# A change to a kernel

A Trainium2 kernel in Tile. Each change is traced through the code before it is run; then its result is given, and at the end why.

## The inputs

The reference program's inputs, by name, type and shape:

~~~text
x: float32 [8, 48, 48, 192]
L0_conv_in_proj_w: float32 [768, 192]
L0_conv_conv_w: float32 [384, 1, 3, 3]
L0_conv_conv_b: float32 [384]
L0_conv_x_proj_w: float32 [4, 44, 384]
L0_conv_dt_w: float32 [4, 384, 12]
L0_conv_dt_bias: float32 [4, 384]
L0_conv_A_logs: float32 [1536, 16]
L0_conv_Ds: float32 [1536]
L0_conv_ln_w: float32 [384]
L0_conv_ln_b: float32 [384]
L0_conv_out_proj_w: float32 [192, 384]
L1_conv_in_proj_w: float32 [4, 768, 192]
L1_conv_conv_w: float32 [4, 384, 1, 3]
L1_conv_conv_b: float32 [4, 384]
L1_conv_x_proj_w: float32 [4, 44, 384]
L1_conv_dt_proj_w: float32 [4, 384, 12]
L1_conv_dt_proj_b: float32 [4, 384]
L1_conv_A_log: float32 [4, 384, 16]
L1_conv_D_skip: float32 [4, 384]
L1_conv_out_proj_w: float32 [4, 192, 384]
~~~

## The kernel

This version passes the check below.

~~~python
from contextlib import ExitStack
import numpy as np
import concourse.bass as bass
import concourse.tile as tile
from concourse import mybir
from concourse.masks import make_identity
from concourse._compat import with_exitstack
F32 = mybir.dt.float32
AF = mybir.ActivationFunctionType
ALU = mybir.AluOpType
PSUM = bass.MemoryType.PSUM
DRAM = bass.MemoryType.DRAM
NIMG = 8
S = 48
L = S * S
C = 192
CP = 96
NM = 2
DI = 384
P = 128
NJ = 3
N = 16
R = 12
E = R + 2 * N
RT = 8
T = RT * S
NC = L // T
TB = T // P
NS = 2
NSEG = N * NJ
MID = (10, 26)
GROUP = 6
DIRECT = ((3, 9, 13), (2, 6, 10, 14))
EVERY = (8, 5)
def mirrored(ap):
    (pstep, pnum), (step, num) = ap.ap
    return bass.AP(ap.tensor, ap.offset + (num - 1) * step, [(pstep, pnum), (-step, num)])
def rows(ap):
    return ap.rearrange("p (a b) -> p a b", b=S)
class Common:
    def __init__(self, ctx, tc):
        self.tc, self.nc = tc, tc.nc
        nc = self.nc
        self.const = ctx.enter_context(tc.tile_pool(name="const", bufs=1))
        self.ps_y = ctx.enter_context(tc.tile_pool(name="ps_y", bufs=1, space=PSUM))
        self.ps_b = ctx.enter_context(tc.tile_pool(name="ps_b", bufs=3, space=PSUM))
        self.ps_w = ctx.enter_context(tc.tile_pool(name="ps_w", bufs=1, space=PSUM))
        self.dram = ctx.enter_context(tc.tile_pool(name="dram", bufs=1, space=DRAM))
        self.bcd = ctx.enter_context(tc.tile_pool(name="bcd", bufs=3, space=DRAM))
        self.later = []
        self.free = [0, 1]
        self.ident = self.const.tile([P, P], F32, name="ident")
        make_identity(nc, self.ident)
        self.gmat = self.const.tile([CP, CP], F32, name="gmat")
        nc.gpsimd.memset(self.gmat, 1.0 / GROUP)
        g3 = self.gmat.rearrange("p (g c) -> p g c", c=GROUP)
        ng = CP // GROUP
        nc.gpsimd.affine_select(
            out=g3, in_=g3, compare_op=ALU.is_ge, fill=0.0,
            base=0, pattern=[[-GROUP, ng], [0, GROUP]], channel_multiplier=1,
        )
        nc.gpsimd.affine_select(
            out=g3, in_=g3, compare_op=ALU.is_ge, fill=0.0,
            base=GROUP - 1, pattern=[[GROUP, ng], [0, GROUP]], channel_multiplier=-1,
        )
    def bank(self, name):
        while not self.free:
            yield None
        k = self.free.pop(0)
        return self.ps_w.tile([P, 512], F32, tag=f"wk{k}", name=name), k
    def give(self, k):
        self.free.append(k)
    def negative_exp(self, a):
        self.nc.scalar.activation(a, a, AF.Exp)
        self.nc.vector.tensor_scalar(a, a, -1.0, None, ALU.mult)
    def diagonals(self, out, w):
        for i in range(w.shape[1]):
            self.nc.vector.tensor_scalar(out[:, i, :], self.ident, w[:, i : i + 1], None, ALU.mult)
    def group_norm(self, pool, st, scale, shift, eps):
        nc = self.nc
        mv = pool.tile([CP, NM, 2], F32, tag="gn_mv", name="gn_mv", bufs=2)
        for m in range(NM):
            nc.vector.bn_aggr(mv[:, m, :], st[:, m].rearrange("p c s -> p (c s)"))
        mean = pool.tile([CP, NM], F32, tag="gn_mean", name="gn_mean", bufs=2)
        ps, k = yield from self.bank("gn_ps")
        nc.tensor.matmul(ps[:CP, :NM], self.gmat, mv[:, :, 0], start=True, stop=True)
        yield 1, 2
        nc.vector.tensor_copy(mean, ps[:CP, :NM])
        d = pool.tile([CP, NM], F32, tag="gn_d", name="gn_d", bufs=2)
        nc.vector.tensor_tensor(d, mv[:, :, 0], mean, ALU.subtract)
        nc.vector.tensor_tensor(d, d, d, ALU.mult)
        nc.vector.tensor_tensor(d, d, mv[:, :, 1], ALU.add)
        yield 0, 2
        nc.tensor.matmul(ps[:CP, 2 * NM : 3 * NM], self.gmat, d, start=True, stop=True)
        yield 1, 2
        nc.vector.tensor_scalar(scale, ps[:CP, 2 * NM : 3 * NM], eps, None, ALU.add)
        self.give(k)
        nc.scalar.activation(scale, scale, AF.Sqrt)
        yield 0, 2
        nc.vector.reciprocal(scale, scale)
        nc.vector.scalar_tensor_tensor(shift, mean, -1.0, scale, ALU.mult, ALU.mult)
        yield 0, 1
    def project(self, pool, pair):
        nc = self.nc
        dt = pool.tile([P, 2, NJ, T], F32, tag="dt", name="dt", bufs=2)
        bc = self.bcd.tile([2, N, T], F32, tag="bc", name="bc")
        bt = pool.tile([P, 2, TB, E], F32, tag="bt", name="bt", bufs=2)
        for i, item in enumerate(pair):
            wts = item["wts"]
            ps, k = yield from self.bank("xd_ps")
            psv = rows(ps[:E, :T])
            for j in range(NJ):
                nc.tensor.matmul(
                    psv, wts["xp"][:, j, :], item["u"](j), start=(j == 0), stop=(j == NJ - 1)
                )
                yield 1, j // (NJ - 1)
            xd = pool.tile([E, T], F32, tag="xd", name="xd", bufs=1)
            nc.scalar.copy(xd, ps[:E, :T])
            self.give(k)
            nc.sync.dma_start(bc[i], xd[R + N : E, :])
            yield 0, 2
            ps, k = yield from self.bank("bt_ps")
            for b in range(TB):
                nc.tensor.transpose(
                    ps[:, b * E : (b + 1) * E], xd[:, b * P : (b + 1) * P], self.ident[:E, :E]
                )
            yield 0.5, 1
            nc.scalar.copy(bt[:, i].rearrange("p b e -> p (b e)"), ps[:, : TB * E])
            self.give(k)
            for j in range(NJ):
                ps, k = yield from self.bank("dt_ps")
                nc.tensor.matmul(
                    ps[:, :T], wts["dtw"][:, j * P : (j + 1) * P], xd[:R, :], start=True, stop=True
                )
                yield 0.7, 1
                nc.vector.tensor_scalar(
                    dt[:, i, j, :], ps[:, :T], wts["dtb"][:, j : j + 1], None, ALU.add
                )
                self.give(k)
            item.update(bt=bt[:, i], bc=bc[i])
        yield 0, 1
        nc.scalar.activation(dt, dt, AF.Softplus)
        for i, item in enumerate(pair):
            item["dt"] = dt[:, i]
    def product(self, pool, item, j):
        if j == 0:
            item["du"] = pool.tile([P, NJ, T], F32, tag="du", name="du", bufs=2)
        self.nc.gpsimd.tensor_tensor(
            rows(item["du"][:, j, :]), rows(item["dt"][:, j, :]), item["u"](j), ALU.mult
        )
        item["multiplied"] = j == NJ - 1
    def turned(self, pool, item):
        nc, du = self.nc, item["du"]
        dtu = pool.tile([P, TB, DI], F32, tag="dtu", name="dtu", bufs=2)
        for b in range(TB):
            ps, k = yield from self.bank("du_ps")
            for j in range(NJ):
                nc.tensor.transpose(
                    ps[:, j * P : (j + 1) * P], du[:, j, b * P : (b + 1) * P], self.ident
                )
            yield 0.5, 1
            nc.scalar.copy(dtu[:, b, :], ps[:, :DI])
            self.give(k)
        item["dtu"] = dtu
    def spread(self, pool, bc, n):
        t = pool.tile([P, 2, T], F32, tag="cc", name="cc", bufs=3)
        row = bc[n : n + 2, :]
        src = bass.AP(row.tensor, row.offset, [(0, P), (1, 2 * T)])
        self.nc.sync.dma_start(t.rearrange("p n t -> p (n t)"), src)
        return t
    def stream(self, pool, items, direct, every, begin, decay, scan, finish, rate):
        nc = self.nc
        total = len(items) * NSEG
        das, bts, ccs, bps, hs = {}, {}, {}, {}, {}
        work = self.later
        state = dict(credit=0.0)
        def advance(s, until=None):
            state["credit"] = min(state["credit"] + rate, 2 * rate)
            tried = set()
            while "dt" not in until if until else state["credit"] > 0:
                able = [w for w in work if (until or w[1] <= s) and id(w) not in tried]
                if not able:
                    return
                w = min(able, key=lambda w: w[0])
                try:
                    did = next(w[2])
                except StopIteration:
                    work.remove(w)
                    continue
                if did is None:
                    tried.add(id(w))
                    continue
                tried.clear()
                state["credit"] -= did[0]
                w[1] = s + did[1]
        def decays(s):
            i, r = divmod(s, NSEG)
            n, j = divmod(r, NJ)
            item = items[i]
            if s % NS == 0:
                das[s // NS] = decay()
            a, views = das[s // NS]
            dst, src = views(a[:, s % NS, :], item["dt"][:, j, :])
            nc.scalar.activation(dst, src, AF.Exp, scale=item["A"][:, j, n : n + 1])
        def fetch(s):
            i, r = divmod(s, NSEG)
            if r % (2 * NJ) == 0:
                ccs[i, r // (2 * NJ)] = self.spread(pool, items[i]["bc"], r // NJ)
        tiles = [(n, b) for n in range(N) if n not in direct for b in range(TB)]
        def weigh(s):
            i, r = divmod(s, NSEG)
            item = items[i]
            p, r = divmod(r, 2 * NJ)
            todo = [(n, b) for n in (2 * p, 2 * p + 1) if n not in direct for b in range(TB)]
            if r >= len(todo):
                return
            n, b = todo[r]
            if b == 0:
                bts[i, n] = pool.tile([P, TB, DI], F32, tag="bT", name="bT", bufs=3)
            to, of, by = bts[i, n][:, b, :], item["dtu"][:, b, :], item["bt"][:, b, R + n : R + n + 1]
            if tiles.index((n, b)) % every == every - 1:
                nc.gpsimd.tensor_tensor(to, of, by.to_broadcast((P, DI)), ALU.mult)
            else:
                nc.scalar.activation(to, of, AF.Copy, scale=by)
        def place(s):
            i, r = divmod(s, NSEG)
            n, j = divmod(r, NJ)
            item = items[i]
            bps[s] = ps = self.ps_b.tile([P, 512], F32, tag="b", name="b")
            for b in range(TB):
                if n in direct:
                    of = item["bt"][:, b, R + n : R + n + 1].to_broadcast((P, P))
                else:
                    of = bts[i, n][:, b, j * P : (j + 1) * P]
                nc.tensor.transpose(ps[:, b * P : (b + 1) * P], of, self.ident)
        def multiply(s):
            i, r = divmod(s, NSEG)
            n, j = divmod(r, NJ)
            if n in direct:
                b = bps[s][:, :T]
                nc.vector.tensor_tensor(b, b, items[i]["du"][:, j, :], ALU.mult)
        def gather(f):
            i, r = divmod(f * NS, NSEG)
            p, r = divmod(r // NS, NJ)
            cc, h = ccs[i, p], hs[f]
            c = cc if r == 1 else cc[:, r // 2, :].unsqueeze(1).to_broadcast((P, NS, T))
            nc.gpsimd.tensor_tensor(h, h, c, ALU.mult)
        def add(s):
            i, r = divmod(s, NSEG)
            n, j = divmod(r, NJ)
            item = items[i]
            if r == 0:
                item["sum"] = [
                    self.ps_y.tile([P, 512], F32, tag=f"y{b}", name="y") for b in range(TB)
                ]
            h = hs[s // NS]
            for b in range(TB):
                nc.tensor.matmul(
                    item["sum"][b][:, j * P : (j + 1) * P], h[:, s % NS, b * P : (b + 1) * P],
                    self.ident, is_transpose=True, skip_group_check=True,
                    start=(n == 0 and j == 0), stop=(n == N - 1 and j == NJ - 1),
                )
            if s % NS == NS - 1:
                del hs[s // NS]
        def leave(item):
            yt = pool.tile([P, TB, DI], F32, tag="yt", name="yt", bufs=1)
            for b in range(TB):
                nc.scalar.copy(yt[:, b, :], item["sum"][b][:, :DI])
            def y(j):
                ps, k = yield from self.bank("yb_ps")
                for b in range(TB):
                    nc.tensor.transpose(
                        ps[:, b * P : (b + 1) * P], yt[:, b, j * P : (j + 1) * P], self.ident
                    )
                yield 0.5, 1
                return ps[:, :T], k
            item["y"] = y
            return finish(item)
        def prepare(p):
            yield from begin(p)
            yield from self.project(pool, items[2 * p : 2 * p + 2])
        DECAY, WEIGH, FETCH, PLACE, ADD = 4, 8, 10, 2, 5
        for _ in prepare(0):
            pass
        for j in range(NJ):
            self.product(pool, items[0], j)
        for _ in self.turned(pool, items[0]):
            pass
        adds = []
        for s in range(-FETCH, total + ADD + 2):
            i, r = divmod(s, NSEG)
            if 0 <= s < total and i + 1 < len(items):
                if r == ADD + 2 and i % 2 == 0 and i + 2 < len(items):
                    work.append([s + NSEG + MID[1] - ADD - 6, s, prepare(i // 2 + 1)])
                at, odd = divmod(r - MID[i % 2], 2)
                if 0 <= at < NJ and not odd:
                    advance(s, items[i + 1])
                    self.product(pool, items[i + 1], at)
                elif at == NJ and not odd:
                    work.append([(i + 1) * NSEG - WEIGH - 1, s, self.turned(pool, items[i + 1])])
            if 0 <= s + FETCH < total:
                fetch(s + FETCH)
            if 0 <= s + WEIGH < total:
                weigh(s + WEIGH)
            if 0 <= s + DECAY < total:
                decays(s + DECAY)
            if 0 <= s + PLACE < total:
                place(s + PLACE)
            if 0 <= s < total:
                if r % NS == 0:
                    hs[s // NS] = pool.tile([P, NS, T], F32, tag="h", name="h", bufs=4)
                multiply(s)
                scan(items[i], r, hs[s // NS], das[s // NS][0], bps.pop(s))
                if r % NS == NS - 1:
                    das.pop(s // NS)
            if s > 0 and s % NS == 0 and s <= total:
                gather(s // NS - 1)
            if s >= 0:
                advance(s)
            if 0 <= s - ADD < total:
                adds.append(s - ADD)
            if i == 0 or not ADD <= r < ADD + 2:
                for at in adds[:2]:
                    add(at)
                del adds[:2]
            if r == ADD - 1 and i > 0:
                work.append([s + NSEG // 2, s + 1, leave(items[i - 1])])
        while work:
            s += 1
            advance(s)
@with_exitstack
def layer0(ctx, cm, x, x2, w, norm):
    tc, nc = cm.tc, cm.nc
    wp = ctx.enter_context(tc.tile_pool(name="l0_w", bufs=1))
    pool = ctx.enter_context(tc.tile_pool(name="l0_p", bufs=2))
    def load(name):
        t = wp.tile(list(w[name].shape), F32, name=f"l0_{name}")
        nc.scalar.dma_start(t, w[name])
        return t
    win, cw, cb, xp, dtw, dtb = [load(n) for n in ("in", "conv_w", "conv_b", "xp", "dtw", "dtb")]
    A, D, lnw, lnb, wout = [load(n) for n in ("A", "D", "ln_w", "ln_b", "out")]
    cm.negative_exp(A)
    diag = wp.tile([P, NJ * 9, P], F32, name="l0_diag")
    cm.diagonals(diag, cw.rearrange("p j k -> p (j k)"))
    dsum = wp.tile([P, NJ], F32, name="l0_dsum")
    nc.vector.tensor_tensor(dsum, D[:, 0, :], D[:, 1, :], ALU.add)
    nc.vector.tensor_tensor(dsum, dsum, D[:, 2, :], ALU.add)
    nc.vector.tensor_tensor(dsum, dsum, D[:, 3, :], ALU.add)
    ones = wp.tile([P, P], F32, name="l0_ones")
    nc.gpsimd.memset(ones, 1.0 / DI)
    eps = wp.tile([P, 1], F32, name="l0_eps")
    nc.gpsimd.memset(eps, 1e-6)
    pad = wp.tile([P, S + 2, S + 2], F32, name="pad")
    nc.gpsimd.memset(pad, 0.0)
    u = wp.tile([P, NJ, L], F32, name="u")
    acc = wp.tile([P, NJ, L], F32, name="acc")
    carry = wp.tile([P, N * NJ], F32, name="carry")
    vs = [cm.dram.tile([P, NJ, L], F32, name=f"v{b}") for b in range(NIMG)]
    def piece(b, c):
        xc = pool.tile([CP, NM, T], F32, tag="xc", name="xc", bufs=4)
        nc.sync.dma_start(xc, x[b][:, :, c * T : (c + 1) * T])
        return xc
    def normed(xc, gn, out=None):
        out = xc if out is None else out
        for m in range(NM):
            nc.scalar.activation(
                out[:, m, :], xc[:, m, :], AF.Identity,
                scale=gn[:, 0, m : m + 1], bias=gn[:, 1, m : m + 1],
            )
    gns, done = {}, set()
    def prologue(b):
        gn = gns[b] = pool.tile([CP, 2, NM], F32, tag="gn", name="gn", bufs=3)
        st = pool.tile([CP, NM, NC, 6], F32, tag="gn_st", name="gn_st", bufs=1)
        nxt = piece(b, 0)
        for c in range(NC):
            xc, nxt = nxt, piece(b, c + 1) if c + 1 < NC else None
            yield 0, 4
            for m in range(NM):
                nc.vector.bn_stats(st[:, m, c, :], xc[:, m, :])
        yield from cm.group_norm(pool, st, gn[:, 0], gn[:, 1], 1e-5)
        for j in range(NJ):
            nxt = piece(b, 0)
            for c in range(NC):
                xc, nxt = nxt, piece(b, c + 1) if c + 1 < NC else None
                normed(xc, gn)
                yield 0, 2
                ps, k = yield from cm.bank("xi_ps")
                for m in range(NM):
                    nc.tensor.matmul(
                        ps[:, :T], win[:, m, j * P : (j + 1) * P], xc[:, m, :],
                        start=(m == 0), stop=(m == NM - 1),
                    )
                    yield 1, m
                nc.vector.tensor_copy(
                    pad[:, 1 + c * RT : 1 + (c + 1) * RT, 1 : S + 1], rows(ps[:, :T])
                )
                cm.give(k)
            yield 0, 2
            for c in range(NC):
                ps, k = yield from cm.bank("cv_ps")
                for t in range(9):
                    ky, kx = divmod(t, 3)
                    nc.tensor.matmul(
                        rows(ps[:, :T]), diag[:, j * 9 + t, :],
                        pad[:, c * RT + ky : (c + 1) * RT + ky, kx : kx + S],
                        start=(t == 0), stop=(t == 8),
                    )
                    yield 1, t // 8
                v = pool.tile([P, T], F32, tag="v", name="v", bufs=2)
                nc.scalar.activation(v, ps[:, :T], AF.Identity, bias=cb[:, j : j + 1])
                cm.give(k)
                nc.sync.dma_start(vs[b][:, j, c * T : (c + 1) * T], v)
        done.add(b)
    def enter(b, part):
        q = slice(part * L // 3, (part + 1) * L // 3)
        if part == 0:
            assert b in done
            for i in range(3):
                qi = slice(i * L // 3, (i + 1) * L // 3)
                nc.sync.dma_start(u[:, :, qi], vs[b][:, :, qi])
            yield 0, 8
        nc.scalar.activation(u[:, :, q], u[:, :, q], AF.Silu)
        yield 0, 4
    def tail(b, c):
        cs = slice(c * T, (c + 1) * T)
        a = acc[:, :, cs]
        gn = gns[b]
        xr = piece(b, c)
        ps, k = yield from cm.bank("mu_ps")
        for j in range(NJ):
            nc.tensor.matmul(ps[:, :T], ones, a[:, j, :], start=(j == 0), stop=(j == NJ - 1))
            yield 1, j // (NJ - 1)
        nc.vector.tensor_tensor(
            a, a, ps[:, :T].unsqueeze(1).to_broadcast((P, NJ, T)), ALU.subtract
        )
        cm.give(k)
        yield 0, 1
        sq = pool.tile([P, NJ, T], F32, tag="z", name="sq", bufs=1)
        nc.scalar.activation(sq, a, AF.Square)
        xc = pool.tile([CP, NM, T], F32, tag="xc", name="xn", bufs=4)
        normed(xr, gn, xc)
        yield 0, 2
        ps, k = yield from cm.bank("var_ps")
        for j in range(NJ):
            nc.tensor.matmul(ps[:, :T], ones, sq[:, j, :], start=(j == 0), stop=(j == NJ - 1))
            yield 1, j // (NJ - 1)
        rs = sq[:, 0, :]
        nc.scalar.activation(rs, ps[:, :T], AF.Ln, bias=eps)
        cm.give(k)
        nc.scalar.activation(rs, rs, AF.Exp, scale=-0.5)
        yield 0, 2
        nc.vector.tensor_tensor(a, a, rs.unsqueeze(1).to_broadcast((P, NJ, T)), ALU.mult)
        yield 0, 1
        z = pool.tile([P, NJ, T], F32, tag="z", name="z", bufs=1)
        for j in range(NJ):
            ps, k = yield from cm.bank("z_ps")
            for m in range(NM):
                nc.tensor.matmul(
                    ps[:, :T], win[:, m, DI + j * P : DI + (j + 1) * P], xc[:, m, :],
                    start=(m == 0), stop=(m == NM - 1),
                )
                yield 1, m
            nc.scalar.copy(z[:, j, :], ps[:, :T])
            cm.give(k)
            nc.scalar.activation(
                a[:, j, :], a[:, j, :], AF.Identity,
                bias=lnb[:, j : j + 1], scale=lnw[:, j : j + 1],
            )
        yield 0, 1
        nc.scalar.activation(z, z, AF.Silu)
        yield 0, 2
        for j in range(NJ):
            nc.gpsimd.tensor_tensor(a[:, j, :], a[:, j, :], z[:, j, :], ALU.mult)
            yield 0, 2
        if c == 0:
            gns[b, 1] = pool.tile([CP, NM, NC, 6], F32, tag="x2_st", name="x2_st", bufs=1)
        st = gns[b, 1]
        for m in range(NM):
            ps, k = yield from cm.bank("o_ps")
            for j in range(NJ):
                nc.tensor.matmul(
                    ps[:CP, :T], wout[:, j, m * CP : (m + 1) * CP], a[:, j, :],
                    start=(j == 0), stop=(j == NJ - 1),
                )
                yield 1, j // (NJ - 1)
            nc.vector.tensor_tensor(xr[:, m, :], xr[:, m, :], ps[:CP, :T], ALU.add)
            cm.give(k)
            nc.vector.bn_stats(st[:, m, c, :], xr[:, m, :])
        nc.sync.dma_start(x2[b][:, :, cs], xr)
        if c == NC - 1:
            yield from cm.group_norm(pool, st, norm[:, b, 0], norm[:, b, 1], 1e-5)
        done.add((b, c))
    def seen(t, j, k, c):
        order = "p (h w) -> p h w" if k % 2 == 0 else "p (h w) -> p w h"
        return t[:, j, :].rearrange(order, w=S)[:, c * RT : (c + 1) * RT, :]
    items = []
    for b in range(NIMG):
        for k in range(4):
            rev = k >= 2
            order = range(NC - 1, -1, -1) if rev else range(NC)
            for n, c in enumerate(order):
                items.append(dict(
                    b=b, k=k, c=c, reverse=rev, start=(n == 0), last=(n == NC - 1), A=A[:, k],
                    wts=dict(xp=xp[:, k], dtw=dtw[:, k, :], dtb=dtb[:, k, :]),
                    u=lambda j, k=k, c=c: seen(u, j, k, c),
                ))
    per = 4 * NC
    def begin(p):
        b, i = divmod(2 * p, per)
        if i < NC:
            while p > 0 and not items[2 * p - 1].get("multiplied"):
                yield None
            yield from enter(b, i // 2)
    def decay():
        return pool.tile([P, NS, T], F32, tag="a", name="a", bufs=4), lambda a, dt: (a, dt)
    def scan(item, at, h, a, b):
        order = mirrored if item["reverse"] else (lambda v: v)
        if item["start"] and at == 0:
            nc.gpsimd.memset(carry, 0.0)
        s = at % NS
        nc.vector.tensor_tensor_scan(
            order(h[:, s, :]), order(a[:, s, :]), order(b[:, :T]),
            carry[:, at : at + 1], ALU.mult, ALU.add,
        )
        if s == NS - 1 and not item["last"]:
            nc.gpsimd.tensor_copy(
                carry[:, at + 1 - NS : at + 1], h[:, :, 0 if item["reverse"] else T - 1]
            )
    def finish(item):
        b, k, c, y = item["b"], item["k"], item["c"], item["y"]
        for j in range(NJ):
            yj, bank = yield from y(j)
            yj = rows(yj)
            a = seen(acc, j, k, c)
            if k == 0:
                nc.vector.scalar_tensor_tensor(
                    a, seen(u, j, k, c), dsum[:, j : j + 1], yj, ALU.mult, ALU.add
                )
            else:
                nc.vector.tensor_tensor(a, a, yj, ALU.add)
            cm.give(bank)
    tails = {}
    def closing(item):
        b, k, c = item["b"], item["k"], item["c"]
        if k == 0 and b > 0:
            while (b - 1, c) not in done:
                yield next(tails[b - 1], (0, 0))
        yield from finish(item)
        if k == 3 and item["last"]:
            tails[b] = meanwhile(b)
            cm.later.append([1e9, 0, tails[b]])
    def meanwhile(b):
        for c in range(NC):
            yield from tail(b, c)
        if b + 2 < NIMG:
            yield from prologue(b + 2)
    for _ in prologue(0):
        pass
    if NIMG > 1:
        cm.later.append([1e9, 0, prologue(1)])
    cm.stream(pool, items, DIRECT[0], EVERY[0], begin, decay, scan, closing, 0.6)
@with_exitstack
def layer1_stage(ctx, cm, stage, src, x2, dst, w, norm):
    tc, nc = cm.tc, cm.nc
    wp = ctx.enter_context(tc.tile_pool(name=f"s{stage}_w", bufs=1))
    pool = ctx.enter_context(tc.tile_pool(name=f"s{stage}_p", bufs=2))
    def load(name):
        v = w[name]
        v = v[:, 2 * stage : 2 * stage + 2]
        t = wp.tile(list(v.shape), F32, name=f"s{stage}_{name}")
        nc.scalar.dma_start(t, v)
        return t
    cb, xp, dtw, dtb = [load(n) for n in ("conv_b", "xp", "dtw", "dtb")]
    A, D, wout = [load(n) for n in ("A", "D", "out")]
    cm.negative_exp(A)
    K = 3
    taps = wp.tile([CP, 2, K, NM, DI], F32, name=f"s{stage}_taps")
    winz = wp.tile([CP, 2, NM, DI], F32, name=f"s{stage}_winz")
    cw = pool.tile([CP, 2, K, DI], F32, tag="uz", name="cw", bufs=2)
    v = w["conv_w"][:, 2 * stage : 2 * stage + 2]
    nc.scalar.dma_start(
        cw.rearrange("p d k e -> p (d k e)"), bass.AP(v.tensor, v.offset, [(0, CP), (1, 2 * K * DI)])
    )
    wx = pool.tile([CP, 2, NM, DI], F32, tag="uz", name="wx", bufs=2)
    for d in range(2):
        v = w["in"][:, 2 * stage + d]
        nc.scalar.dma_start(wx[:, d], v[:, :, :DI])
        nc.scalar.dma_start(winz[:, d], v[:, :, DI:])
        for k in range(K):
            for m in range(NM):
                nc.vector.tensor_tensor(taps[:, d, k, m, :], wx[:, d, m, :], cw[:, d, k, :], ALU.mult)
    das = [wp.tile([P, NS, T], F32, name=f"s{stage}_da{i}") for i in range(5)]
    for da in das:
        nc.gpsimd.memset(da.rearrange("p n (s t) -> p (n s) t", t=S)[:, :, 0], 0.0)
    PAD = K - 1
    xns = [wp.tile([CP, NM, RT, S + 2 * PAD], F32, name=f"s{stage}_xn{i}") for i in range(2)]
    for xn in xns:
        nc.gpsimd.memset(xn, 0.0)
    def lines(xn, m, d, k):
        r = xn[:, m]
        if d == 0:
            return r[:, :, PAD - k : PAD - k + S]
        v = r[:, :, PAD + k : PAD + k + S]
        part, seqs, (step, num) = v.ap
        return bass.AP(v.tensor, v.offset + (num - 1) * step, [part, seqs, (-step, num)])
    raws = {}
    def fetch(b):
        raws[b] = wp.tile([CP, NM, L], F32, tag="raw", name="raw")
        nc.sync.dma_start(raws[b], src[b])
    def begin(p):
        b, c = divmod(p, NC)
        xn = xns[p % 2]
        for m in range(NM):
            to = xn[:, m, :, PAD : PAD + S]
            of = raws[b][:, m, :].rearrange("p (b a) -> p a b", a=S)[:, c * RT : (c + 1) * RT, :]
            if stage == 0:
                nc.vector.tensor_scalar(
                    to, of, norm[:, b, 0, m : m + 1], norm[:, b, 1, m : m + 1], ALU.mult, ALU.add
                )
            else:
                nc.vector.tensor_copy(to, of)
        if c == NC - 1 and b + 1 < NIMG:
            fetch(b + 1)
        yield 0, 2
        uz = pool.tile([P, 2, 2 * NJ, T], F32, tag="uz", name="uz", bufs=2)
        for d in range(2):
            for j in range(NJ):
                ps, bank = yield from cm.bank("xc_ps")
                for k in range(K):
                    for m in range(NM):
                        nc.tensor.matmul(
                            rows(ps[:, :T]), taps[:, d, k, m, j * P : (j + 1) * P],
                            lines(xn, m, d, K - 1 - k),
                            start=(k == 0 and m == 0), stop=(k == K - 1 and m == NM - 1),
                        )
                        yield 1, int(k == K - 1 and m == NM - 1)
                nc.scalar.activation(uz[:, d, j, :], ps[:, :T], AF.Identity, bias=cb[:, d, j : j + 1])
                cm.give(bank)
            for j in range(NJ):
                ps, bank = yield from cm.bank("z_ps")
                for m in range(NM):
                    nc.tensor.matmul(
                        rows(ps[:, :T]), winz[:, d, m, j * P : (j + 1) * P], lines(xn, m, d, 0),
                        start=(m == 0), stop=(m == NM - 1),
                    )
                    yield 1, m
                nc.scalar.copy(uz[:, d, NJ + j, :], ps[:, :T])
                cm.give(bank)
        yield 0, 1
        nc.scalar.activation(uz, uz, AF.Silu)
        for d in range(2):
            items[2 * p + d].update(
                u=lambda j, d=d: rows(uz[:, d, j, :]), own=uz[:, d, :NJ, :], z=uz[:, d, NJ:, :]
            )
        yield 0, 4
    turn = [0]
    def decay():
        da = das[turn[0] % len(das)]
        turn[0] += 1
        return da, lambda a, dt: (rows(a)[:, :, 1:], rows(dt)[:, :, 1:])
    def scan(item, at, h, a, b):
        s = at % NS
        nc.vector.tensor_tensor_scan(h[:, s, :], a[:, s, :], b[:, :T], 0.0, ALU.mult, ALU.add)
    def finish(item):
        b, d, c, y, u, z = (item[n] for n in ("b", "d", "c", "y", "own", "z"))
        cs = slice(c * T, (c + 1) * T)
        for j in range(NJ):
            yj, bank = yield from y(j)
            nc.vector.scalar_tensor_tensor(
                u[:, j, :], u[:, j, :], D[:, d, j : j + 1], yj, ALU.mult, ALU.add
            )
            cm.give(bank)
            yield 0, 1
            nc.gpsimd.tensor_tensor(z[:, j, :], z[:, j, :], u[:, j, :], ALU.mult)
        if d == 0:
            return
        yield 0, 2
        gated = (item["other"]["z"], z)
        o = pool.tile([CP, NM, T], F32, tag="o", name="o", bufs=1)
        if stage == 1:
            nc.sync.dma_start(o, x2[b][:, :, cs])
        for m in range(NM):
            ps, bank = yield from cm.bank("o_ps")
            for e in range(2):
                for j in range(NJ):
                    nc.tensor.matmul(
                        ps[:CP, :T], wout[:, e, j, m * CP : (m + 1) * CP], gated[e][:, j, :],
                        start=(e == 0 and j == 0), stop=(e == 1 and j == NJ - 1),
                    )
                    yield 1, int(e == 1 and j == NJ - 1)
            if stage == 0:
                nc.scalar.copy(o[:, m, :], ps[:CP, :T])
            else:
                nc.vector.tensor_tensor(o[:, m, :], o[:, m, :], ps[:CP, :T], ALU.add)
            cm.give(bank)
        nc.sync.dma_start(dst[b][:, :, cs], o)
    items = []
    for b in range(NIMG):
        for c in range(NC):
            for d in range(2):
                items.append(dict(
                    b=b, d=d, c=c, A=A[:, d], wts=dict(xp=xp[:, d], dtw=dtw[:, d, :], dtb=dtb[:, d, :])
                ))
            items[-1]["other"] = items[-2]
    fetch(0)
    cm.stream(pool, items, DIRECT[1], EVERY[1], begin, decay, scan, finish, 1.05)
@with_exitstack
def whole(ctx, tc, x, out, w0, w1):
    cm = Common(ctx, tc)
    x2 = [cm.dram.tile([CP, NM, L], F32, name=f"x2_{b}") for b in range(NIMG)]
    xw = [cm.dram.tile([CP, NM, L], F32, name=f"xw_{b}") for b in range(NIMG)]
    norm = cm.const.tile([CP, NIMG, 2, NM], F32, name="norm")
    with tc.manual_schedule(engines=None):
        layer0(cm, [x[b] for b in range(NIMG)], x2, w0, norm)
        layer1_stage(cm, 0, x2, None, xw, w1, norm)
        layer1_stage(cm, 1, xw, x2, [out[b] for b in range(NIMG)], w1, norm)
def laid_out(a):
    def inner(v):
        v = v.reshape(*v.shape[:-1], NJ, P)
        return np.moveaxis(v, -1, 0)
    def model(v):
        v = v.reshape(*v.shape[:-2], NM, CP, v.shape[-1])
        return np.moveaxis(v, -2, 0)
    t = {}
    t["x"] = a["x"].reshape(NIMG, L, NM, CP).transpose(0, 3, 2, 1)
    g = lambda n: a["L0_conv_" + n]
    t["w0_in"] = model(g("in_proj_w").T)
    t["w0_conv_w"] = np.moveaxis(inner(g("conv_w").reshape(DI, 9).T), 1, 2)
    t["w0_conv_b"] = inner(g("conv_b"))
    t["w0_xp"] = np.moveaxis(inner(g("x_proj_w")), 2, 3)
    t["w0_dtw"] = g("dt_w").transpose(2, 0, 1)
    t["w0_dtb"] = inner(g("dt_bias"))
    t["w0_A"] = np.moveaxis(inner(g("A_logs").reshape(4, DI, N).transpose(0, 2, 1)), 2, 3)
    t["w0_D"] = inner(g("Ds").reshape(4, DI))
    t["w0_ln_w"] = inner(g("ln_w"))
    t["w0_ln_b"] = inner(g("ln_b"))
    t["w0_out"] = np.moveaxis(inner(g("out_proj_w")), 1, 2)
    g = lambda n: a["L1_conv_" + n]
    t["w1_in"] = model(g("in_proj_w").transpose(0, 2, 1))
    t["w1_conv_w"] = g("conv_w").reshape(4, DI, 3).transpose(0, 2, 1)[None]
    t["w1_conv_b"] = inner(g("conv_b"))
    t["w1_xp"] = np.moveaxis(inner(g("x_proj_w")), 2, 3)
    t["w1_dtw"] = g("dt_proj_w").transpose(2, 0, 1)
    t["w1_dtb"] = inner(g("dt_proj_b"))
    t["w1_A"] = np.moveaxis(inner(g("A_log").transpose(0, 2, 1)), 2, 3)
    t["w1_D"] = inner(g("D_skip"))
    t["w1_out"] = np.moveaxis(inner(g("out_proj_w")), 2, 3)
    return {k: np.ascontiguousarray(v) for k, v in t.items()}
def kernel(**inputs):
    import concourse.bacc as _bacc
    from concourse.bass_utils import run_bass_kernel_spmd as _run
    t = laid_out({k: np.asarray(v) for k, v in inputs.items()})
    nc = _bacc.Bacc("TRN2", target_bir_lowering=False, num_devices=1)
    aps = {
        k: nc.dram_tensor(f"in_{k}", v.shape, mybir.dt.from_np(v.dtype), kind="ExternalInput").ap()
        for k, v in t.items()
    }
    out = nc.dram_tensor("out_0", (NIMG, CP, NM, L), F32, kind="ExternalOutput").ap()
    w0 = {k[3:]: v for k, v in aps.items() if k.startswith("w0_")}
    w1 = {k[3:]: v for k, v in aps.items() if k.startswith("w1_")}
    with tile.TileContext(nc) as tc:
        whole(tc, aps["x"], out, w0, w1)
    r = _run(nc, [{f"in_{k}": v for k, v in t.items()}], core_ids=[0])
    y = r.results[0]["out_0"]
    return y.transpose(0, 3, 2, 1).reshape(NIMG, S, S, C)
~~~

## The check

Each version is built for the chip and then run in the instruction-level simulator with its race detector on. The run must end, and the outputs must be finite and agree with the reference within bounds. A version can fail by a data race, a semaphore race, a deadlock, NaN or inf, wrong values, a read of memory that it has not written, or a refusal by the build. The simulator fills memory that was never written with NaN and refuses most reads of bytes that still belong to an earlier tile. Tile gives a tile its slot at its first write; tiles of one tag take their slots in the order in which the code first writes them, while other ready work may be reordered; a deadlock over slots is found when the kernel is built. The race detector takes semaphore waits and drains, with what follows from them, as order. Queue order serves between TensorE's matmuls and transposes, except in the row-tile case below; on another engine it does not order a compute instruction's write after an earlier compute instruction's read, whatever the distance. It also counts as data races, when nothing orders them, two engines on one PSUM bank and 32-partition quadrant, reads included; two matmuls from different row tiles of one tiling mode into one bank and quadrant; and two Pool instructions in which different Q7 cores both read or both write the same 16 partitions, the cores being counted from each operand's start partition. A wait on an engine's compute instruction covers its earlier compute instructions. Most reads of SBUF or PSUM bytes last written under another tensor's name are refused, padding included.

## Change 1, to the kernel above

~~~diff
--- before.py
+++ after.py
@@ -30,8 +30,7 @@
 NSEG = N * NJ
 MID = (10, 26)
 GROUP = 6
-DIRECT = ((3, 9, 13), (2, 6, 10, 14))
-EVERY = (8, 5)
+DIRECT = ((5, 11), (2, 6, 10, 14))
 def mirrored(ap):
     (pstep, pnum), (step, num) = ap.ap
     return bass.AP(ap.tensor, ap.offset + (num - 1) * step, [(pstep, pnum), (-step, num)])
@@ -102,7 +101,7 @@
         yield 0, 1
     def project(self, pool, pair):
         nc = self.nc
-        dt = pool.tile([P, 2, NJ, T], F32, tag="dt", name="dt", bufs=2)
+        dts = []
         bc = self.bcd.tile([2, N, T], F32, tag="bc", name="bc")
         bt = pool.tile([P, 2, TB, E], F32, tag="bt", name="bt", bufs=2)
         for i, item in enumerate(pair):
@@ -127,6 +126,8 @@
             yield 0.5, 1
             nc.scalar.copy(bt[:, i].rearrange("p b e -> p (b e)"), ps[:, : TB * E])
             self.give(k)
+            dt = pool.tile([P, NJ, T], F32, tag="dt", name="dt", bufs=3)
+            dts.append(dt)
             for j in range(NJ):
                 ps, k = yield from self.bank("dt_ps")
                 nc.tensor.matmul(
@@ -134,14 +135,14 @@
                 )
                 yield 0.7, 1
                 nc.vector.tensor_scalar(
-                    dt[:, i, j, :], ps[:, :T], wts["dtb"][:, j : j + 1], None, ALU.add
+                    dt[:, j, :], ps[:, :T], wts["dtb"][:, j : j + 1], None, ALU.add
                 )
                 self.give(k)
             item.update(bt=bt[:, i], bc=bc[i])
         yield 0, 1
-        nc.scalar.activation(dt, dt, AF.Softplus)
-        for i, item in enumerate(pair):
-            item["dt"] = dt[:, i]
+        for item, dt in zip(pair, dts):
+            nc.scalar.activation(dt, dt, AF.Softplus)
+            item["dt"] = dt
     def product(self, pool, item, j):
         if j == 0:
             item["du"] = pool.tile([P, NJ, T], F32, tag="du", name="du", bufs=2)
@@ -168,7 +169,7 @@
         src = bass.AP(row.tensor, row.offset, [(0, P), (1, 2 * T)])
         self.nc.sync.dma_start(t.rearrange("p n t -> p (n t)"), src)
         return t
-    def stream(self, pool, items, direct, every, begin, decay, scan, finish, rate):
+    def stream(self, pool, items, direct, begin, decay, scan, finish, rate, held):
         nc = self.nc
         total = len(items) * NSEG
         das, bts, ccs, bps, hs = {}, {}, {}, {}, {}
@@ -206,7 +207,6 @@
             i, r = divmod(s, NSEG)
             if r % (2 * NJ) == 0:
                 ccs[i, r // (2 * NJ)] = self.spread(pool, items[i]["bc"], r // NJ)
-        tiles = [(n, b) for n in range(N) if n not in direct for b in range(TB)]
         def weigh(s):
             i, r = divmod(s, NSEG)
             item = items[i]
@@ -217,11 +217,10 @@
             n, b = todo[r]
             if b == 0:
                 bts[i, n] = pool.tile([P, TB, DI], F32, tag="bT", name="bT", bufs=3)
-            to, of, by = bts[i, n][:, b, :], item["dtu"][:, b, :], item["bt"][:, b, R + n : R + n + 1]
-            if tiles.index((n, b)) % every == every - 1:
-                nc.gpsimd.tensor_tensor(to, of, by.to_broadcast((P, DI)), ALU.mult)
-            else:
-                nc.scalar.activation(to, of, AF.Copy, scale=by)
+            nc.scalar.activation(
+                bts[i, n][:, b, :], item["dtu"][:, b, :], AF.Copy,
+                scale=item["bt"][:, b, R + n : R + n + 1],
+            )
         def place(s):
             i, r = divmod(s, NSEG)
             n, j = divmod(r, NJ)
@@ -279,7 +278,7 @@
         def prepare(p):
             yield from begin(p)
             yield from self.project(pool, items[2 * p : 2 * p + 2])
-        DECAY, WEIGH, FETCH, PLACE, ADD = 4, 8, 10, 2, 5
+        DECAY, WEIGH, FETCH, PLACE, ADD = 5, 8, 10, 2, 5
         for _ in prepare(0):
             pass
         for j in range(NJ):
@@ -308,7 +307,7 @@
                 place(s + PLACE)
             if 0 <= s < total:
                 if r % NS == 0:
-                    hs[s // NS] = pool.tile([P, NS, T], F32, tag="h", name="h", bufs=4)
+                    hs[s // NS] = pool.tile([P, NS, T], F32, tag="h", name="h", bufs=held)
                 multiply(s)
                 scan(items[i], r, hs[s // NS], das[s // NS][0], bps.pop(s))
                 if r % NS == NS - 1:
@@ -380,10 +379,11 @@
         yield from cm.group_norm(pool, st, gn[:, 0], gn[:, 1], 1e-5)
         for j in range(NJ):
             nxt = piece(b, 0)
+            yield 0, 8
             for c in range(NC):
                 xc, nxt = nxt, piece(b, c + 1) if c + 1 < NC else None
                 normed(xc, gn)
-                yield 0, 2
+                yield 0, 3
                 ps, k = yield from cm.bank("xi_ps")
                 for m in range(NM):
                     nc.tensor.matmul(
@@ -426,6 +426,7 @@
         a = acc[:, :, cs]
         gn = gns[b]
         xr = piece(b, c)
+        yield 0, 1
         ps, k = yield from cm.bank("mu_ps")
         for j in range(NJ):
             nc.tensor.matmul(ps[:, :T], ones, a[:, j, :], start=(j == 0), stop=(j == NJ - 1))
@@ -558,7 +559,7 @@
         pass
     if NIMG > 1:
         cm.later.append([1e9, 0, prologue(1)])
-    cm.stream(pool, items, DIRECT[0], EVERY[0], begin, decay, scan, closing, 0.6)
+    cm.stream(pool, items, DIRECT[0], begin, decay, scan, closing, 0.6, 5)
 @with_exitstack
 def layer1_stage(ctx, cm, stage, src, x2, dst, w, norm):
     tc, nc = cm.tc, cm.nc
@@ -576,12 +577,13 @@
     K = 3
     taps = wp.tile([CP, 2, K, NM, DI], F32, name=f"s{stage}_taps")
     winz = wp.tile([CP, 2, NM, DI], F32, name=f"s{stage}_winz")
-    cw = pool.tile([CP, 2, K, DI], F32, tag="uz", name="cw", bufs=2)
+    raw = wp.tile([CP, NM * L], F32, tag="raw", name="cw")
+    cw = raw[:, : 2 * K * DI].rearrange("p (d k e) -> p d k e", d=2, k=K)
+    wx = raw[:, 2 * K * DI : 2 * (K + NM) * DI].rearrange("p (d m e) -> p d m e", d=2, m=NM)
     v = w["conv_w"][:, 2 * stage : 2 * stage + 2]
     nc.scalar.dma_start(
-        cw.rearrange("p d k e -> p (d k e)"), bass.AP(v.tensor, v.offset, [(0, CP), (1, 2 * K * DI)])
+        raw[:, : 2 * K * DI], bass.AP(v.tensor, v.offset, [(0, CP), (1, 2 * K * DI)])
     )
-    wx = pool.tile([CP, 2, NM, DI], F32, tag="uz", name="wx", bufs=2)
     for d in range(2):
         v = w["in"][:, 2 * stage + d]
         nc.scalar.dma_start(wx[:, d], v[:, :, :DI])
@@ -607,23 +609,27 @@
     def fetch(b):
         raws[b] = wp.tile([CP, NM, L], F32, tag="raw", name="raw")
         nc.sync.dma_start(raws[b], src[b])
-    def begin(p):
+    made, gated, finished = set(), set(), set()
+    def inputs(p):
         b, c = divmod(p, NC)
         xn = xns[p % 2]
         for m in range(NM):
             to = xn[:, m, :, PAD : PAD + S]
             of = raws[b][:, m, :].rearrange("p (b a) -> p a b", a=S)[:, c * RT : (c + 1) * RT, :]
             if stage == 0:
-                nc.vector.tensor_scalar(
-                    to, of, norm[:, b, 0, m : m + 1], norm[:, b, 1, m : m + 1], ALU.mult, ALU.add
+                nc.scalar.activation(
+                    to, of, AF.Identity,
+                    scale=norm[:, b, 0, m : m + 1], bias=norm[:, b, 1, m : m + 1],
                 )
             else:
-                nc.vector.tensor_copy(to, of)
+                nc.scalar.copy(to, of)
         if c == NC - 1 and b + 1 < NIMG:
             fetch(b + 1)
         yield 0, 2
-        uz = pool.tile([P, 2, 2 * NJ, T], F32, tag="uz", name="uz", bufs=2)
         for d in range(2):
+            while 2 * p + d >= 5 and 2 * p + d - 5 not in finished:
+                yield None
+            u = pool.tile([P, NJ, T], F32, tag="u", name="u", bufs=5)
             for j in range(NJ):
                 ps, bank = yield from cm.bank("xc_ps")
                 for k in range(K):
@@ -634,25 +640,45 @@
                             start=(k == 0 and m == 0), stop=(k == K - 1 and m == NM - 1),
                         )
                         yield 1, int(k == K - 1 and m == NM - 1)
-                nc.scalar.activation(uz[:, d, j, :], ps[:, :T], AF.Identity, bias=cb[:, d, j : j + 1])
+                nc.scalar.activation(u[:, j, :], ps[:, :T], AF.Identity, bias=cb[:, d, j : j + 1])
                 cm.give(bank)
+            items[2 * p + d].update(own=u, u=lambda j, u=u: rows(u[:, j, :]))
+        made.add(p)
+    def gates(p):
+        for d in range(2):
+            while p > 1 and 2 * p - 3 not in finished:
+                yield None
+            items[2 * p + d]["z"] = z = pool.tile([P, NJ, T], F32, tag="z", name="z", bufs=4)
             for j in range(NJ):
                 ps, bank = yield from cm.bank("z_ps")
                 for m in range(NM):
                     nc.tensor.matmul(
-                        rows(ps[:, :T]), winz[:, d, m, j * P : (j + 1) * P], lines(xn, m, d, 0),
-                        start=(m == 0), stop=(m == NM - 1),
+                        rows(ps[:, :T]), winz[:, d, m, j * P : (j + 1) * P],
+                        lines(xns[p % 2], m, d, 0), start=(m == 0), stop=(m == NM - 1),
                     )
                     yield 1, m
-                nc.scalar.copy(uz[:, d, NJ + j, :], ps[:, :T])
+                nc.scalar.copy(z[:, j, :], ps[:, :T])
                 cm.give(bank)
+        gated.add(p)
+    def begin(p):
+        if p == 0:
+            yield from inputs(0)
+        else:
+            while p not in made or p - 1 not in gated:
+                yield None
         yield 0, 1
-        nc.scalar.activation(uz, uz, AF.Silu)
         for d in range(2):
-            items[2 * p + d].update(
-                u=lambda j, d=d: rows(uz[:, d, j, :]), own=uz[:, d, :NJ, :], z=uz[:, d, NJ:, :]
-            )
+            nc.scalar.activation(items[2 * p + d]["own"], items[2 * p + d]["own"], AF.Silu)
+            if p > 0:
+                silu_z(2 * p - 2 + d)
+        due = (2 * p + 1) * NSEG - 4
+        cm.later.append([due, 0, gates(p)])
+        if p + 1 < len(items) // 2:
+            cm.later.append([due, 0, inputs(p + 1)])
         yield 0, 4
+    def silu_z(i):
+        nc.scalar.activation(items[i]["z"], items[i]["z"], AF.Silu)
+        items[i]["gate"] = items[i]["z"]
     turn = [0]
     def decay():
         da = das[turn[0] % len(das)]
@@ -662,7 +688,16 @@
         s = at % NS
         nc.vector.tensor_tensor_scan(h[:, s, :], a[:, s, :], b[:, :T], 0.0, ALU.mult, ALU.add)
     def finish(item):
-        b, d, c, y, u, z = (item[n] for n in ("b", "d", "c", "y", "own", "z"))
+        b, d, c, y, u = (item[n] for n in ("b", "d", "c", "y", "own"))
+        p = b * NC + c
+        if p + 1 == len(items) // 2 and d == 0:
+            while p not in gated:
+                yield None
+            silu_z(2 * p)
+            silu_z(2 * p + 1)
+        while "gate" not in item:
+            yield None
+        z = item["gate"]
         cs = slice(c * T, (c + 1) * T)
         for j in range(NJ):
             yj, bank = yield from y(j)
@@ -673,9 +708,10 @@
             yield 0, 1
             nc.gpsimd.tensor_tensor(z[:, j, :], z[:, j, :], u[:, j, :], ALU.mult)
         if d == 0:
+            finished.add(2 * p)
             return
         yield 0, 2
-        gated = (item["other"]["z"], z)
+        both = (item["other"]["z"], z)
         o = pool.tile([CP, NM, T], F32, tag="o", name="o", bufs=1)
         if stage == 1:
             nc.sync.dma_start(o, x2[b][:, :, cs])
@@ -684,7 +720,7 @@
             for e in range(2):
                 for j in range(NJ):
                     nc.tensor.matmul(
-                        ps[:CP, :T], wout[:, e, j, m * CP : (m + 1) * CP], gated[e][:, j, :],
+                        ps[:CP, :T], wout[:, e, j, m * CP : (m + 1) * CP], both[e][:, j, :],
                         start=(e == 0 and j == 0), stop=(e == 1 and j == NJ - 1),
                     )
                     yield 1, int(e == 1 and j == NJ - 1)
@@ -694,6 +730,7 @@
                 nc.vector.tensor_tensor(o[:, m, :], o[:, m, :], ps[:CP, :T], ALU.add)
             cm.give(bank)
         nc.sync.dma_start(dst[b][:, :, cs], o)
+        finished.add(2 * p + 1)
     items = []
     for b in range(NIMG):
         for c in range(NC):
@@ -703,7 +740,7 @@
                 ))
             items[-1]["other"] = items[-2]
     fetch(0)
-    cm.stream(pool, items, DIRECT[1], EVERY[1], begin, decay, scan, finish, 1.05)
+    cm.stream(pool, items, DIRECT[1], begin, decay, scan, finish, 0.9, 6)
 @with_exitstack
 def whole(ctx, tc, x, out, w0, w1):
     cm = Common(ctx, tc)
~~~

### Trace

1. The hunks in order.
- `DIRECT`: layer 0 is now (5, 11). `EVERY` goes.
- `project`: the pair tile `dt` (bufs=2, 9216 B per partition) becomes one tile per item, tag "dt", bufs=3, 4608 B each. Softplus runs per item.
- `stream`: takes `held`. `weigh` runs on ScalarE only.
- `DECAY` goes from 4 to 5. Tag "h" gets 5 bufs in layer 0 and 6 in layer 1.
- `prologue` and `tail`: longer yields.
- layer 1 weights: `cw` and `wx` become views of a "raw" tile.
- layer 1 `begin`: split into `inputs`, `gates` and `begin`, with tags "u" (5) and "z" (4) and sets `made`, `gated`, `finished`.
- `finish`: waits for `gate`. Rate is 0.9.

2. `weigh` on ScalarE. The operand `by` was a [P,1] view broadcast for Pool and is now `scale=` of a Copy activation, as the other branch already had it. All operands lie in SBUF. For n=5, `place` broadcasts the `bt` column and `multiply` multiplies by `du`; for n=3, which is no longer direct, `todo` includes it, so `bts[i, 3]` is written. Legal and complete.

3. `DECAY` = 5 against "a" with bufs=4 in layer 0. At s=2k+1, `decays(2k+6)` opens tile k+3, which takes the slot of tile k-1. Segments 2k-2 and 2k-1 were scanned at steps up to 2k-1, earlier in the code. The five fixed `das` of layer 1 have more room. At the start, s=-5 opens tile 0. Closed.

4. Space. Layer 0 changes by -18432 + 13824 for "dt" and +3072 for "h", that is -1536 B, so it is smaller than the passing sum. Layer 1: pool tags h 18432, dt 13824, bt 2112, xd 1536, du 9216, dtu 9216, cc 9216, bT 13824, yt 4608, o 3072, u 23040, z 18432 make 126528 B. The weights (raw 18432, taps 18432, winz 6144, das 15360, xns 6656, wout 4608, dtw 3072, others about 1500) make about 74200. With about 1 KB of constants, near 202000 B against about 212992 usable. It fits.

5. The "raw" views: 2·3·384 = 2304 floats, then 1536, ends at 3840 of 4608. `wx` is written for both d before its multiplies read it. `fetch(0)` then takes the slot after the last tap multiply in the code. Closed.

6. Is the lifetime of `dt` served by three slots? Items 0, 1, 2 get slots 0, 1, 2, and item 3 gets slot 0, held by item 0. In general item 2p+3 replaces item 2p. After its Softplus, the readers of item 2p's tile are `product` and `decays`, which reads `item["dt"][:, j, :]` for all 48 segments. With DECAY 5 the last read is emitted at r=42 of item 2p.

7. When does the code first write item 2p+3's `dt`? `prepare` is appended at r = ADD + 2 = 7 of item 2p. Take layer 0, item 6, so `prepare(4)` makes items 8 and 9. `begin(4)` has i=8, not below NC=6, so it does nothing and projection starts at r=7. Costs: first item 3 + 0.5 + 2.1 = 5.6, second item up to its first `dt` addition 3 + 0.5 + 0.7 = 4.2, total 9.8. `leave(items[5])` and `turned(items[7])` add 1.5 each and have nearer deadlines. The tails and prologues sit at 1e9. At 0.6 per step, 12.8 credits take about 21 steps, so the first write of item 9's `dt` lands near r=28. The reads at r=29 to 42 of item 6's tile come after it in the code.

8. Could a line hold it back? `project` has no wait before `dt = pool.tile(... bufs=3)`. The deadline s+63 only ranks the work; positive credit lets it run early. A low-priority generator may hold one of the two banks, but the other stays free for the projection. In the old code the pair tile replaced pair p-1, whose last decay came before item 2p's r=7, so any speed was safe. That property has gone.

9. First trip. `enter(0, 1)` waits until item 1 is multiplied at s=14, then yields 4, so projection starts at s=18. With `turned` at 1.5, item 3's `dt` is written at about s=35. This is also before 42.

10. What happens there? The addition on VectorE needs slot 0, and the slot is released only when all accessors of item 6's tile are done. Those are ScalarE exponentials for segments up to 47. The "a" ring holds 4 tiles of 2 segments, so the exponential of segment r+8 or so needs the scan of segment r+1, which is on VectorE behind the blocked addition. At r=28, tiles for segments 36 on need scans of 28/29 and later; the scan of 29 is issued after the addition. VectorE waits for ScalarE and ScalarE waits for VectorE: a cycle, if each engine keeps code order.

11. Does each engine keep code order? The body runs inside `tc.manual_schedule(engines=None)`. What None means is not printed, and free reordering could move scans ahead of the blocked addition. The hand pipeline of `stream` and the guards for "u" (`2 * p + d - 5 not in finished`) and "z" (`2 * p - 3 not in finished`) make sense only when emission order is issue order. The Trainium skill's overview gives each engine its own instruction stream, and the PSUM page calls VectorE and ScalarE queues strict FIFO, so a blocked head stops what follows.

12. Layer 1 guards. "u": item 5 waits for item 0 finished; the set is filled after the last read of `u` by the Pool multiply, so the slot is free in code order. "z": pair p waits for item 2p-3, whose `finished.add` follows the output matmuls that read both z tiles. `xns[p % 2]` is read by `gates(p)`, and `inputs(p+2)` is appended by `begin(p+1)`, which needs `p in gated`. These hold.

13. Last pair: `finish` with d=0 waits for `p in gated`, then applies both Silu calls. `gates(47)` was appended by `begin(47)` with p>1 and item 91 finished earlier. No generator cycle.

14. Weighing: operands, space and the u/z rings hold. The "dt" ring hands a slot over 14 or so steps before its last reader in the code, with no guard, in the ordinary run of layer 0. The forecast is a deadlock over slots, found when the kernel is built; what remains open is how far the scheduler may reorder.

Verdict before the run: it deadlocks (chance of passing: 24 in 100).

### Result

The version deadlocked.

~~~text
DeadlockException: Deadlock detected!
Tile cc_1355 (needed by I-1356, InstDMACopy from kernel.py::170) is waiting for a slot of tag 'cc' (without tag= or offset=, a tile's tag is its name) of pool 'l0_p' (bufs=3); all of that tag's slots are held by cc_1077, cc_1169, cc_1266.
Tile dt_1260 (needed by I-1277, InstTensorScalarPtr from kernel.py::137) is waiting for a slot of tag 'dt' (without tag= or offset=, a tile's tag is its name) of pool 'l0_p' (bufs=3); all of that tag's slots are held by dt_1071, dt_616, dt_638.
Tile dt_ps_1278 (needed by I-1279, InstMatmult from kernel.py::133) is waiting for a slot of tag 'wk0' of pool 'ps_w' (bufs=1); all of that tag's slots are held by dt_ps_1261.
Tile bT_1298 (needed by I-1299, InstActivation from kernel.py::220) is waiting for a slot of tag 'bT' (without tag= or offset=, a tile's tag is its name) of pool 'l0_p' (bufs=3); all of that tag's slots are held by bT_1156, bT_1197, bT_1249.
If the tiles on a line above must be live at the same time, raise bufs= for their tag or give some of them another tag.
  line 798, in kernel: with tile.TileContext(nc) as tc:
~~~

## Trying a fix

Steps 9 and 10 found it: dt_616, dt_638 and dt_1071 are items 0, 1 and 2; dt_1260 is item 3, its addition I-1277 blocked on item 0's slot. Item 3 must wait for item 0's last decay; a fourth buffer's 4608 B would overfill layer 0.

~~~diff
--- before.py
+++ after.py
@@ -100,5 +100,6 @@
         nc.vector.scalar_tensor_tensor(shift, mean, -1.0, scale, ALU.mult, ALU.mult)
         yield 0, 1
-    def project(self, pool, pair):
+    def project(self, pool, items, p):
+        pair = items[2 * p : 2 * p + 2]
         nc = self.nc
         dts = []
@@ -127,4 +128,7 @@
             nc.scalar.copy(bt[:, i].rearrange("p b e -> p (b e)"), ps[:, : TB * E])
             self.give(k)
+            q = 2 * p + i - 3
+            while q >= 0 and "decayed" not in items[q]:
+                yield None
             dt = pool.tile([P, NJ, T], F32, tag="dt", name="dt", bufs=3)
             dts.append(dt)
@@ -204,4 +208,6 @@
             dst, src = views(a[:, s % NS, :], item["dt"][:, j, :])
             nc.scalar.activation(dst, src, AF.Exp, scale=item["A"][:, j, n : n + 1])
+            if r == NSEG - 1:
+                item["decayed"] = True
         def fetch(s):
             i, r = divmod(s, NSEG)
@@ -278,5 +284,5 @@
         def prepare(p):
             yield from begin(p)
-            yield from self.project(pool, items[2 * p : 2 * p + 2])
+            yield from self.project(pool, items, p)
         DECAY, WEIGH, FETCH, PLACE, ADD = 5, 8, 10, 2, 5
         for _ in prepare(0):
~~~

The flag is set at r=42 of item 2p, so item 2p+3's first addition follows every reader of its slot. The wait holds no PSUM bank and ends well before the forced advance at r=26 of item 2p+1. Layer 1 uses the same guard, and space is unchanged. The remaining risk is a hidden fault: the later preparation shifts other work, and the longer yields may leave a prologue unfinished at the assertion in enter. Chance of passing: 80 in 100.

The patched version passed the check.

The run confirms that the wait on `decayed` removes the deadlock and that no second fault shows, the `enter` assertion included; no chip ran the patched version. It cures the fault without more order than the ring needs. It keeps three buffers and gives up projecting item 2p+3's `dt` before item 2p's last decay. That a fourth buffer would overfill layer 0 rests on a count that no run tested.

## Why change 1 failed

The rule, as step 10 has it and the message bears out: a slot passes on only when all accessors of its tile are done, here after its last reader. Where the engines hold the written order, as the result supports here, a reader written after the new tenant's first write deadlocks if it waits, through any engine, on work behind that write; a reader written before that write does not stand behind it. Before the change the pair tile saw to this: pair p+1 replaced pair p-1, whose decays all came before `prepare` was appended.

On a chip. The build stops while the instructions are being ordered, so no program exists and nothing reaches a chip.

The trace in hindsight. Steps 6 to 9 decided it: three slots, item 3 on item 0's slot, last read emitted at 42. Step 10 has the right blocked addition, but its return path is not the one reported: it lets the "a" ring stop ScalarE directly on VectorE ("ScalarE waits for VectorE"), and the message lists no wait for tag 'a'. It shows an activation of `weigh` waiting for `bT` and a matmul waiting for wk0, likely the links between the two engines. Step 9's "about s=35" recounts as 9.8 + 1.5 = 11.3 credits at 0.6, 19 steps after 18, so near 37 without saved credit; still before 42. The wait that step 9 gives to `enter(0, 1)` is in `begin`. Step 5 has `wx` written for both d before its multiplies; the loop loads and multiplies one d at a time, which changes nothing here. Step 11 left open whether `manual_schedule(engines=None)` keeps code order; the result supports that it does. The layer 1 guards of steps 12 and 13 are left standing by the patched version.

To carry over. When a change leaves a ring fewer items' worth of slots, as by splitting a group's tile into per-item tiles, compare the step where the new tile's first write is emitted with the step of the old tenant's last read, especially where a credit scheduler may run the writer early.
